# A change to a kernel

A Trainium2 kernel in Tile. Each change is traced through the code before it is run; then its result is given, and at the end why.

## The inputs

The reference program's inputs, by name, type and shape:

~~~text
L0_attn_x: float32 [32, 512, 256]
L0_attn_dn_g: float32 [256]
L0_attn_dn_b: float32 [256]
L0_attn_gates_w: float32 [256, 768]
L0_attn_gates_b: float32 [768]
L0_attn_lr_w: float32 [256, 1]
L0_attn_lr_b: float32 [1]
L0_attn_out_w: float32 [256, 256]
L0_attn_out_b: float32 [256]
L0_attn_mn_g: float32 [256]
L0_attn_mn_b: float32 [256]
L0_attn_w1: float32 [256, 256]
L0_attn_b1: float32 [256]
L0_attn_w2: float32 [256, 256]
L0_attn_b2: float32 [256]
L0_ffn_w_gate: int32 [768, 256]
L0_ffn_w_up: int32 [768, 256]
L0_ffn_w_down: int32 [256, 768]
~~~

## The kernel

This version passes the check below. Parts that the changes do not touch are left out, as marked.

~~~python
from contextlib import ExitStack
from itertools import chain
import concourse.bass as bass
import concourse.tile as tile
from concourse import mybir
from concourse.bass import ts
from concourse.masks import make_identity
from concourse._compat import with_exitstack
F32 = mybir.dt.float32
I32 = mybir.dt.int32
AF = mybir.ActivationFunctionType
ALU = mybir.AluOpType
AX = mybir.AxisListType
P = 128
B = 32
EPS = 1e-5
WSCALE = 1.0 / 127.0
@with_exitstack
def kernel_body(
    ctx: ExitStack,
    tc: tile.TileContext,
    x: bass.AP,
# ... lines 23 to 34 left out
    w2: bass.AP,
    b2: bass.AP,
    w_gate: bass.AP,
    w_up: bass.AP,
    w_down: bass.AP,
    out: bass.AP,
):
    nc = tc.nc
    N, T, C = x.shape
    HID = w_gate.shape[0]
    NT = T // P
    NF = C // P
    NH = HID // P
    NB = P // B
    LEAD = 8
    NS = 2
    PLAIN = 12
    PREPARE = 12 * 1024
    INVERT = 26 * 1024
    INVERT_FIRST = 15 * 1024
    const = ctx.enter_context(tc.tile_pool(name="const", bufs=1))
    ident = const.tile([P, P], F32)
    make_identity(nc, ident)
    half = const.tile([P, NS * NT], F32)
    nc.gpsimd.memset(half, 0.5)
    neghalf = const.tile([P, 2 * NT], F32)
    nc.gpsimd.memset(neghalf, -0.5)
    def zeros(shape, name):
        t = const.tile(shape, F32, name=name)
        nc.gpsimd.memset(t, 0.0)
        return t
    xparts = [zeros([P, NT, 3, B], f"xparts{i}") for i in range(NS)]
    wparts = [zeros([P, NT, 2, B], f"wparts{i}") for i in range(NS)]
    yfull = [zeros([P, NT, P], f"yfull{i}") for i in range(NS)]
    wk = ctx.enter_context(tc.tile_pool(name="wk", bufs=2))
    small = ctx.enter_context(tc.tile_pool(name="small", bufs=4))
    dram = ctx.enter_context(tc.tile_pool(name="dram", bufs=2, space=bass.MemoryType.DRAM))
    ps_a = ctx.enter_context(tc.tile_pool(name="ps_a", bufs=3, space=bass.MemoryType.PSUM))
    ps_x = ctx.enter_context(tc.tile_pool(name="ps_x", bufs=1, space=bass.MemoryType.PSUM))
    ps_f = ctx.enter_context(tc.tile_pool(name="ps_f", bufs=4, space=bass.MemoryType.PSUM))
    class Columns:
        def __init__(self, n):
            self.nq = P // (n * NT * NB)
            self.nc = B // self.nq
            self.unit = const.tile([P, self.nc, B], F32, name=f"unit{n}")
            first = small.tile([B, self.nc, B], F32, tag="unit", name=f"first{n}", bufs=2)
            nc.gpsimd.memset(first, 0.0)
            nc.gpsimd.affine_select(
                out=first, in_=first, pattern=[[-1, self.nc], [1, B]],
                compare_op=ALU.not_equal, fill=1.0, base=0, channel_multiplier=-self.nc,
            )
            row = dram.tile([self.nq, self.nc, B], F32, name=f"row{n}")
            nc.gpsimd.dma_start(row, first[: self.nq])
            nc.gpsimd.dma_start(
                self.unit, row.unsqueeze(0).to_broadcast([P // self.nq, self.nq, self.nc, B])
            )
    columns = Columns(NS)
    def load_x(n, dst):
        nc.sync.dma_start(dst, x[n].rearrange("(c p) d -> p c d", p=P))
    def big(name):
        return wk.tile([P, NT, C], F32, tag="a", name=name, bufs=6)
    def load_a(s):
        if s.a is None:
            s.a = big(f"a_{s.n}")
        load_x(s.n, s.a)
    sides = []
    class Side:
        def __init__(self, gen, weight, cols):
            self.gen, self.rate, self.owed = gen, weight / cols, 0.0
            self.over = False
            sides.append(self)
        def run(self, cols):
            self.owed += cols * self.rate
            while self.owed > 0.0 and not self.over:
                w = next(self.gen, self)
                self.over = w is self
                self.owed -= 1.0 if w is None or self.over else w
        def finish(self):
            for _ in self.gen:
                pass
            self.over = True
            if self in sides:
                sides.remove(self)
    def spend(cols):
        for side in sides:
            side.run(cols)
    def by_feature(src, name, queue):
        t = const.tile([P, src.shape[0] // P], F32, tag=name, name=name)
        queue.dma_start(t, src.rearrange("(c p) -> p c", p=P))
        return t
    def matrix(src, name):
        t = const.tile([P, src.shape[0] // P, src.shape[1]], F32, tag=name, name=name)
        nc.sync.dma_start(t, src.rearrange("(c p) o -> p c o", p=P))
        return t
    GC = 3 * C + 1
    LAST = P - 1
    CUTS = [(C, 2 * C), (0, C), (2 * C, GC)]
    wa = const.tile([P, NF, C], F32, name="wa")
    lT = const.tile([P, NF, C], F32, name="lT")
    rv = const.tile([P, NF, C], F32, name="rv")
    beside = ps_x.tile([P, 2, C], F32, name="beside")
    wl = beside[:, 0, :]
    growing = beside[:, 1, :].rearrange("p (c r) -> p c r", r=B)
    obrow = const.tile([P, C], F32, name="obrow")
    sel = const.tile([1, P], F32, name="sel")
    nc.gpsimd.memset(sel, 0.0)
    nc.gpsimd.memset(sel[:, LAST:P], 1.0)
    class Gates:
        def __init__(self, gw):
            self.gw = gw
            self.gb = wk.tile([1, GC], F32, tag="feat", name="gb", bufs=4)
            self.wlast = wk.tile([P, GC], F32, tag="feat", name="wlast", bufs=4)
            self.wt = [wk.tile([P, GC], F32, tag="dp", name=f"wt{f}") for f in range(NF)]
            self.load(*CUTS[0])
            self.dnb = by_feature(dn_b, "dnb", nc.sync)
            self.dng = by_feature(dn_g, "dng", nc.sync)
            self.glast = const.tile([P, 1], F32, name="glast")
            nc.sync.dma_start(self.glast, dn_g[C - 1 : C].partition_broadcast(P))
            self.put = wk.tile([P, NF, P], F32, tag="rhs", name="put", bufs=4)
            nc.gpsimd.memset(self.put, 0.0)
            nc.gpsimd.tensor_copy(self.put[:, :, LAST:P], self.dnb.unsqueeze(2))
        def load(self, lo_, hi_):
            top = min(hi_, 3 * C)
            for f in range(NF):
                nc.scalar.dma_start(
                    self.gw[f][:, lo_:top], gates_w[f * P : (f + 1) * P, lo_:top]
                )
            nc.scalar.dma_start(self.gb[:, lo_:top], gates_b[lo_:top].unsqueeze(0))
            nc.scalar.dma_start(
                self.wlast[:, lo_:top], gates_w[C - 1, lo_:top].partition_broadcast(P)
            )
            if hi_ > top:
                for f in range(NF):
                    nc.scalar.dma_start(self.gw[f][:, top:hi_], lr_w[f * P : (f + 1) * P, :])
                nc.scalar.dma_start(self.gb[:, top:hi_], lr_b.unsqueeze(0))
                nc.scalar.dma_start(
                    self.wlast[:, top:hi_], lr_w[C - 1].partition_broadcast(P)
                )
        def fold(self, lo_, hi_):
            cut = slice(lo_, hi_)
            pb = ps_f.tile([P, 512], F32, tag="mm", name=f"pbias_{lo_}")
            pb = pb[:, : hi_ - lo_]
            for f in range(NF):
                nc.tensor.matmul(
                    pb, lhsT=self.put[:, f, :], rhs=self.gw[f][:, cut],
                    start=(f == 0), stop=False,
                )
# ... lines 182 to 191 left out
            nc.vector.tensor_tensor(
                self.wt[NF - 1][:, cut], self.wt[NF - 1][:, cut], pb, ALU.add
            )
        def keys(self):
            self.fold(*CUTS[0])
            for f in range(NF):
                nc.scalar.copy(wa[:, f, :], self.wt[f][:, C : 2 * C])
        def scratch(self, name):
            self.rooms += 1
            return self.room[:, self.rooms - 1]
        def turned(self, lo_, name):
            dst = self.scratch(name)
            for o in range(NF):
                pt = ps_f.tile([P, 512], F32, tag="mm", name=f"p{name}_{o}")
                for f in range(NF):
                    nc.tensor.transpose(
                        pt[:, ts(f, P)], self.wt[f][:, lo_ + o * P : lo_ + (o + 1) * P], ident
                    )
                nc.scalar.copy(dst[:, o, :], pt[:, :C])
            return dst
        def product(self, dst, leftT, right, name):
            pp = ps_f.tile([P, NF, C], F32, tag="mm", name=f"p{name}")
            for m in range(NF):
                for o in range(NF):
                    nc.tensor.matmul(
                        pp[:, m, :], lhsT=leftT[:, o, ts(m, P)], rhs=right[:, o, :],
                        start=(o == 0), stop=(o == NF - 1),
                    )
            nc.scalar.copy(dst, pp)
        def rest(self):
            nc.vector.tensor_scalar(obrow, self.obs, ident[:, LAST:P], None, ALU.mult)
            self.fold(*CUTS[1])
            self.fold(*CUTS[2])
            kT_ = self.turned(C, "wkT")
            qT_ = self.turned(0, "wqT")
            vT_ = self.turned(2 * C, "wvT")
            self.product(lT, kT_, qT_, "lT")
            self.product(rv, vT_, self.ow, "rv")
            ones = wk.tile([P, P], F32, tag="wl", name="ones")
            nc.gpsimd.memset(ones, 1.0)
            spread_ = wk.tile([P, NF, P], F32, tag="rhs", name="spread", bufs=4)
            pl = ps_f.tile([P, C], F32, tag="mm", name="pwl")
            for f in range(NF):
                nc.vector.tensor_scalar(
                    spread_[:, f, :], ident, self.wt[f][:, 3 * C : GC], None, ALU.mult
                )
                nc.tensor.matmul(
                    pl[:, ts(f, P)], lhsT=ones, rhs=spread_[:, f, :], start=True, stop=True
                )
            nc.scalar.copy(wl, pl)
        def load_rest(self):
            self.load(*CUTS[1])
            self.load(*CUTS[2])
            self.room = wk.tile([P, NH, NF, C], F32, tag="hid", name="room")
            self.rooms = 0
            self.ow = self.scratch("ow")
            nc.scalar.dma_start(self.ow, out_w.rearrange("(c p) o -> p c o", p=P))
            self.obs = wk.tile([P, C], F32, tag="rhs", name="obs", bufs=4)
            nc.scalar.dma_start(self.obs, out_b.partition_broadcast(P))
    wgT = const.tile([P, NF, HID], F32, name="wgT")
    wuT = const.tile([P, NF, HID], F32, name="wuT")
    NP = NH // 2
    wdS = const.tile([P, NP, 7, P], F32, name="wdS")
    class Dequant:
        def __init__(self, src, name, tag, bufs, k):
            rows, self.cols = src.shape
            self.name, self.parts = name, []
            for r0 in range(0, rows // P, k):
                m = min(k, rows // P - r0)
                wi = wk.tile([P, m, self.cols], I32, tag=tag, name=f"{name}_i{r0}", bufs=bufs)
                self.parts.append((r0, m, wi))
            self.src = src
        def load(self):
            for r0, m, wi in self.parts:
                nc.sync.dma_start(
                    wi, self.src[r0 * P : (r0 + m) * P].rearrange("(r p) c -> p r c", p=P)
                )
        def scale(self):
            for r0, m, wi in self.parts:
                nc.gpsimd.tensor_scalar(wi.bitcast(F32), wi, WSCALE, None, ALU.mult)
        def turn(self, dst):
            for r0, m, wi in self.parts:
                wf = wi.bitcast(F32)
                for cc in range(self.cols // P):
                    pt = ps_f.tile([P, 512], F32, tag="mm", name=f"{self.name}_t{cc}_{r0}")
                    for r in range(m):
                        nc.tensor.transpose(pt[:, ts(r, P)], wf[:, r, ts(cc, P)], ident)
                    dst(cc, r0, m, pt[:, : m * P])
                    yield
    def whole_rows(dst):
        def put(cc, r0, m, pt):
            nc.scalar.copy(dst[:, cc, r0 * P : (r0 + m) * P], pt)
        return put
    class Combined:
        def __init__(self):
            self.b12 = wk.tile([P, NP, P], F32, tag="p", name="b12")
        def put(self, cc, r0, m, pt):
            j, k = cc // 2, cc % 2
            nc.scalar.copy(wdS[:, j, k, :], pt[:, :P])
            nc.scalar.copy(wdS[:, j, 6, :] if k else self.b12[:, j, :], pt[:, P:])
            if cc == NH - 1:
                b = lambda i: wdS[:, :, i, :]
                minus = lambda o, x, y: nc.gpsimd.tensor_tensor(o, x, y, ALU.subtract)
                minus(b(5), self.b12, b(0))
                minus(b(3), b(6), b(5))
                minus(b(4), b(6), self.b12)
                minus(b(2), b(1), b(3))
    def stats(src, tag):
        st = small.tile([P, NT, nc.vector.BN_STATS_DIM], F32, tag="bnst", name=f"bnst_{tag}")
        mv = small.tile([P, NT, nc.vector.BN_AGGR_DIM], F32, tag="bnmv", name=f"bnmv_{tag}")
        for c in range(NT):
            nc.vector.bn_stats(st[:, c, :], src[:, c, :])
            nc.vector.bn_aggr(mv[:, c, :], st[:, c, :])
            yield
        return mv
    def rsqrt(dst, src):
        nc.gpsimd.tensor_tensor(dst, src, neghalf[:, : src.shape[1]], ALU.pow)
    class Norm:
        def __init__(self, src, tag):
            self.src, self.tag = src, tag
            self.st = small.tile(
                [P, NT, nc.vector.BN_STATS_DIM], F32, tag="bnst", name=f"bnst_{tag}"
            )
            self.mv = small.tile(
                [P, NT, nc.vector.BN_AGGR_DIM], F32, tag="bnmv", name=f"bnmv_{tag}"
            )
        def measure(self, c):
            for i in (c, c + 1):
                nc.vector.bn_stats(self.st[:, i, :], self.src[:, i, :])
            for i in (c, c + 1):
                nc.vector.bn_aggr(self.mv[:, i, :], self.st[:, i, :])
            if c + 2 == NT:
                ve = small.tile([P, NT], F32, tag="ve", name=f"ve_{self.tag}")
                nc.vector.tensor_scalar(ve, self.mv[:, :, 1], EPS, None, ALU.add)
                self.r = small.tile([P, NT], F32, tag="r", name=f"r_{self.tag}")
                rsqrt(self.r, ve)
                nm = small.tile([P, NT], F32, tag="nmn", name=f"nmn_{self.tag}")
                nc.vector.tensor_scalar(nm, self.mv[:, :, 0], -1.0, None, ALU.mult)
                self.mr = small.tile([P, NT], F32, tag="mr", name=f"mr_{self.tag}")
                nc.gpsimd.tensor_tensor(self.mr, nm, self.r, ALU.mult)
        def apply(self, c, dst):
            nc.scalar.activation(
                dst, self.src[:, c, :], AF.Identity,
                bias=self.mr[:, c : c + 1], scale=self.r[:, c : c + 1],
            )
    def grouped(m):
        return m.rearrange("p (g c i) -> p g c i", g=NB, c=NT)
    def natural(m):
        return m.rearrange("p (c g i) -> p g c i", g=NB, c=NT)
    def to_features(src, dst, tag, plain=False):
        for f in range(NF):
            pt = ps_f.tile([P, 512], F32, tag="mm", name=f"tp_{tag}_{f}")
            for c in range(NT):
                nc.tensor.transpose(pt[:, ts(c, P)], src[:, c, ts(f, P)], ident)
            if plain:
                nc.scalar.copy(dst[:, f, :], pt)
            else:
                nc.scalar.copy(grouped(dst[:, f, :]), natural(pt))
        spend(T)
    class Turn:
        def __init__(self, tag):
            self.tag = tag
            self.blocks = wk.tile([P, NF * NB, NT, B], F32, tag="turn", name=f"turn_{tag}")
            self.plain = self.blocks.rearrange("p q c i -> p (q c i)").rearrange(
                "p (c d) -> p c d", c=NT
            )
        def chunk(self, src, c):
            nc.vector.transpose(self.blocks[:, :, c, :], src)
        def send(self):
            self.way = dram.tile(
                [NF * NB, B, NB, P], F32, tag="way", name=f"way_{self.tag}", bufs=4
            )
            for g in range(NB):
                nc.sync.dma_start(
                    self.way[:, :, g, :].rearrange("q i t -> i q t"),
                    self.blocks[g * B : (g + 1) * B].rearrange("i q c t -> i q (c t)"),
                )
        def fetch(self, dst):
            nc.sync.dma_start(dst, self.way.rearrange("(f q) i g t -> (q i) f (g t)", f=NF))
    def spread(m):
        return m.unsqueeze(1).to_broadcast([P, NT, P])
    class Seq:
        def __init__(self, n):
            self.n = n
            self.a = None
    def normalized(s):
        n = s.n
        mv = yield from stats(s.a, f"a{n}")
        vv = small.tile([P, 2, NT], F32, tag="vv", name=f"vv_{n}")
        nc.vector.tensor_scalar(vv[:, 0, :], mv[:, :, 1], EPS, None, ALU.add)
        nc.vector.scalar_tensor_tensor(
            out=vv[:, 1, :], in0=vv[:, 0, :], scalar=EPS, in1=mv[:, :, 1],
            op0=ALU.mult, op1=ALU.add,
        )
        rr = small.tile([P, 2, NT], F32, tag="rr", name=f"rr_{n}")
        rsqrt(rr.rearrange("p a t -> p (a t)"), vv.rearrange("p a t -> p (a t)"))
        nm = small.tile([P, NT], F32, tag="nm", name=f"nm_{n}")
        nc.vector.tensor_scalar(nm, mv[:, :, 0], -1.0, None, ALU.mult)
        yield
        left = small.tile([P, NT], F32, tag="left", name=f"left_{n}")
        for c in range(NT):
            nc.scalar.activation(
                s.a[:, c, :], s.a[:, c, :], AF.Identity, bias=nm[:, c : c + 1], scale=1.0,
                accum_out=left[:, c : c + 1],
            )
            yield
        nc.vector.tensor_scalar(left, left, 1.0 / C, None, ALU.mult)
        both = small.tile([P, NT], F32, tag="both", name=f"both_{n}")
        nc.vector.tensor_tensor(both, rr[:, 0, :], rr[:, 1, :], ALU.mult)
        s.r2 = small.tile([P, 2, NT], F32, tag="r2", name=f"r2_{n}", bufs=5)
        nc.vector.tensor_tensor(
            s.r2, vv, both.unsqueeze(1).to_broadcast([P, 2, NT]), ALU.mult
        )
        s.hlast = small.tile([P, NT, 1], F32, tag="hlast", name=f"hlast_{n}", bufs=5)
        for c in range(NT):
            nc.vector.tensor_scalar(
                s.a[:, c, :], s.a[:, c, :], left[:, c : c + 1], rr[:, 0, c : c + 1],
                ALU.subtract, ALU.mult,
            )
            nc.gpsimd.tensor_copy(s.hlast[:, c, :], s.a[:, c, C - 1 : C])
            nc.gpsimd.tensor_copy(s.a[:, c, C - 1 : C], s.r2[:, 1, c : c + 1])
            yield
        if n // NS == 1:
            s.ag = wk.tile([P, NF, T], F32, tag="aT", name=f"ag_{n}")
        else:
            s.ag = wk.tile([P, NF, T], F32, tag="feat", name=f"ag_{n}", bufs=4)
        if n >= 2 * NS:
            t = Turn(f"a{n}")
            for c in range(NT):
                t.chunk(s.a[:, c, :], c)
                yield
            t.send()
            for _ in range(4):
                yield
            t.fetch(s.ag)
        yield
    def rates(s):
        n = s.n
        s.lr = small.tile([P, NT], F32, tag="lr", name=f"lr_{n}", bufs=5)
        for c in range(NT):
            junk = wk.tile([P, C], F32, tag="junk", name=f"jl_{n}_{c}", bufs=1)
            nc.vector.tensor_tensor_reduce(
                out=junk, in0=s.a[:, c, :], in1=wl, scale=1.0, scalar=0.0,
                op0=ALU.mult, op1=ALU.add, accum_out=s.lr[:, c : c + 1],
            )
            yield
        nc.vector.tensor_tensor(s.lr, s.lr, s.r2[:, 0, :], ALU.mult)
        yield
    def to_keys(s):
        to_features(s.a, s.ag, f"a{s.n}", plain=True)
    def keys(s, o):
        n = s.n
        if o == 0:
            s.kT = wk.tile([P, NF, T], F32, tag="ka", name=f"kT_{n}")
        pk = ps_a.tile([P, 512], F32, tag="mm", name=f"pk_{n}_{o}")
# ... lines 447 to 456 left out
    def in_order(s):
        if s.n < 2 * NS:
            s.aT = s.ag
            return
        s.aT = wk.tile([P, NF, T], F32, tag="aT", name=f"aT_{s.n}")
        for f in range(NF):
            nc.scalar.copy(natural(s.aT[:, f, :]), grouped(s.ag[:, f, :]))
    def gram(s, j):
        n = s.n
        if j == 0:
            s.gd = wk.tile([P, NT, P], F32, tag="gd", name=f"gd_{n}", bufs=2)
            s.go = {}
        w = (NT - j) * P
        pg = ps_a.tile([P, 512], F32, tag="mm", name=f"pg_{n}_{j}")
# ... lines 471 to 476 left out
        if j < NT - 1:
            s.go[j] = wk.tile([P, w - P], F32, tag=f"go{j}", name=f"go_{n}_{j}", bufs=2)
            nc.scalar.copy(s.go[j], pg[:, P:w])
        spend(NF * w)
    def give(s, given):
        s.gs = wk.tile([P, NT, 2, B], F32, tag="gs", name=f"gs_{s.n}")
        second = s.gd.rearrange("p b (a h r) -> p b a h r", h=2, r=B)[:, :, :, 1, :]
        nc.scalar.copy(s.gs, second)
        s.gs = s.gs.rearrange("p b a r -> p b (a r)")
        for i in range(NB):
            rows = slice(i * B, (i + 1) * B)
            nc.sync.dma_start(
                given[:, i, : B * B].rearrange("b (r c) -> r b c", c=B), s.gd[rows, :, rows]
            )
    def norms(g, given, seqs):
        ss = small.tile([P, NS, NT], F32, tag="ss", name=f"ss_{g}", bufs=2)
# ... lines 493 to 498 left out
        kn = small.tile([P, NS, NT], F32, tag="kn", name=f"kn_{g}", bufs=2)
        nc.gpsimd.tensor_tensor(
            kn.rearrange("p s t -> p (s t)"), ss.rearrange("p s t -> p (s t)"), half, ALU.pow
        )
        yield 4
        for slot, s in enumerate(seqs):
            s.kn = kn[:, slot, :]
            nc.vector.tensor_tensor(s.kn, s.kn, s.r2[:, 0, :], ALU.mult)
        yield
    def invert(g, given, seqs):
        blocks = wk.tile([P, B, B], F32, tag="blocks", name=f"blocks_{g}", bufs=1)
        n, nq, ncol = len(seqs), columns.nq, columns.nc
        nc.sync.dma_start(
            blocks,
            given.rearrange("s b i e -> (s b i) e")[:, : B * B].unsqueeze(1).to_broadcast(
                [n * NT * NB, nq, B * B]
            ),
# ... lines 516 to 520 left out
        few = ps_a.tile([P, 4, P], F32, tag="mm", name=f"few_{g}")
# ... lines 522 to 524 left out
        nc.vector.tensor_tensor(
            blocks, blocks, ndi.unsqueeze(2).to_broadcast([P, B, B]), ALU.mult
        )
        work = lambda name: wk.tile([P, ncol, 2, B], F32, tag="xt", name=f"{name}_{g}")
# ... lines 529 to 531 left out
        above = ps_a.tile([P, B // 2, B], F32, tag="mm", name=f"above_{g}")
        nc.vector.tensor_tensor(
            above, even, kept.unsqueeze(2).to_broadcast([P, B // 2, B]), ALU.mult
        )
        nc.vector.tensor_tensor(odd, odd, above, ALU.add)
        nc.vector.memset(diag, 1.0)
        nc.vector.memset(under, 0.0)
# ... lines 539 to 542 left out
        else:
            xc = ps_a.tile([P, ncol, B], F32, tag="mm", name="growing_0")
        over = lambda m: m.unsqueeze(1).to_broadcast([P, ncol, B // 2])
        own = work("own").rearrange("p c a r -> p a c r")[:, :, :, : B // 2]
        nc.vector.tensor_tensor(xc[:, :, 0::2], columns.unit[:, :, 0::2], over(di[:, 0::2]), ALU.mult)
        nc.vector.tensor_tensor(own[:, 0], columns.unit[:, :, 0::2], over(di[:, 0::2]), ALU.mult)
        nc.vector.tensor_tensor(own[:, 0], own[:, 0], over(kept), ALU.mult)
        nc.vector.tensor_tensor(xc[:, :, 1::2], columns.unit[:, :, 1::2], over(di[:, 1::2]), ALU.mult)
        nc.vector.tensor_tensor(xc[:, :, 1::2], xc[:, :, 1::2], own[:, 0], ALU.add)
        yield 2 * B
        for i in range(2, B, 2):
            t = work(f"xt_{i}")
            w = i + 2
            nc.vector.tensor_tensor(
                t[:, :, :, :w],
                xc[:, :, :w].unsqueeze(2).to_broadcast([P, ncol, 2, w]),
                blocks[:, i : i + 2, :w].unsqueeze(1).to_broadcast([P, ncol, 2, w]),
                ALU.mult,
            )
            nc.vector.tensor_reduce(
                xc[:, :, i : i + 2], t[:, :, :, :w], axis=AX.X, op=ALU.add
            )
            yield 2 * (B + i)
        done = wk.tile([P, ncol, B], F32, tag="xc", name=f"xc_{g}")
        (nc.scalar.copy if g else nc.vector.tensor_copy)(done, xc)
        found = dram.tile([n, NT, NB, B, B], F32, tag=f"found{n}", name=f"found_{g}")
# ... lines 569 to 572 left out
        for k, s in enumerate(seqs):
            s.yb = wk.tile([P, NT, B], F32, tag="yb", name=f"yb_{s.n}")
            nc.sync.dma_start(s.yb, found[k].rearrange("b i c r -> (i c) b r"))
        for k, s in enumerate(seqs):
            for i in range(NB):
                mine = slice(i * B, (i + 1) * B)
# ... lines 579 to 581 left out
    def merge(s):
# ... lines 583 to 588 left out
        s.rhs = wk.tile([P, C], F32, tag="rhs", name=f"rhs_{n}_0", bufs=4)
        nc.vector.tensor_scalar(s.rhs, s.a[:, 0, :], s.kn[:, 0:1], None, ALU.mult)
        yield
        pw = ps_a.tile([P, NT, 2, B], F32, tag="mm", name=f"pw_{n}_32")
# ... lines 593 to 601 left out
        py = ps_a.tile([P, NT, B], F32, tag="mm", name=f"py_{n}_32")
# ... lines 603 to 611 left out
        pw = ps_a.tile([P, NT, 2, B], F32, tag="mm", name=f"pw_{n}_64")
# ... lines 613 to 617 left out
        wl_ = wk.tile([P, NT, 2 * B], F32, tag="wl", name=f"wl_{n}")
# ... lines 619 to 621 left out
        )
        nc.gpsimd.memset(x[quarter[1], :, 0, :], 0.0)
        yield
        py = ps_a.tile([P, NT, 2 * B], F32, tag="mm", name=f"py_{n}_64")
# ... lines 626 to 632 left out
    def solve(s):
# ... lines 634 to 636 left out
        p_ = wk.tile([P, NT - 1, C], F32, tag="p", name=f"p_{n}")
        s.dp = wk.tile([P, NT, C], F32, tag="dp", name=f"dp_{n}")
        for i in range(NT):
            if i == 0:
                rhs = s.rhs
            else:
                rhs = wk.tile([P, C], F32, tag="rhs", name=f"rhs_{n}_{i}", bufs=4)
                pr = ps_a.tile([P, C], F32, tag="mm", name=f"pr_{n}_{i}")
# ... lines 645 to 654 left out
            pu = ps_a.tile([P, C], F32, tag="mm", name=f"pu_{n}_{i}")
# ... lines 656 to 660 left out
    def contract(s, lhs, rhs, nk, name):
        s.pp = ps_a.tile([P, NF, C], F32, tag="mm", name=f"p{name}_{s.n}")
        for o in range(NF):
            for c in range(nk):
                nc.tensor.matmul(
                    s.pp[:, o, :], lhsT=lhs[:, c, ts(o, P)], rhs=rhs[:, c, :],
                    start=(c == 0), stop=(c == nk - 1),
                )
            spend(nk * C)
            yield
    def gather(s):
        yield from contract(s, s.dp, s.a, NT, "f")
        s.fT = wk.tile([P, NF, C], F32, tag="fz", name=f"fT_{s.n}", bufs=4)
        nc.scalar.copy(s.fT, s.pp)
        nc.gpsimd.tensor_copy(s.a[:, :, C - 1 : C], s.hlast)
    def through_values(s):
        yield from contract(s, s.fT, rv, NF, "z")
        s.z = wk.tile([P, NF, C], F32, tag="fz", name=f"z_{s.n}", bufs=4)
        nc.scalar.copy(s.z, s.pp)
    def through_keys(s):
        yield from contract(s, lT, s.z, NF, "m")
        s.m = wk.tile([P, NF, C], F32, tag="fz", name=f"m_{s.n}", bufs=4)
        nc.scalar.copy(s.m[:, : NF - 1, :], s.pp[:, : NF - 1, :])
        nc.vector.tensor_tensor(s.m[:, NF - 1, :], s.pp[:, NF - 1, :], obrow, ALU.add)
    class Project:
        def __init__(self, ps, acc, srcT, w, nk, tag, factor=None):
            self.ps, self.acc, self.srcT, self.w, self.nk, self.tag = ps, acc, srcT, w, nk, tag
            self.factor = factor
        def step(self, c):
            if c % 2 == 0:
                self.po = self.ps.tile([P, 2, C], F32, tag="mm", name=f"po_{self.tag}_{c}")
            for f in range(self.nk):
                src = self.srcT[f] if isinstance(self.srcT, list) else self.srcT[:, f, :]
                nc.tensor.matmul(
                    self.po[:, c % 2, :], lhsT=src[:, ts(c, P)], rhs=self.w[:, f, :],
                    start=(f == 0), stop=(f == self.nk - 1),
                )
            if self.factor is not None and c % 2 == 1:
                for i in (c - 1, c):
                    nc.vector.scalar_tensor_tensor(
                        out=self.acc[:, i, :], in0=self.po[:, i % 2, :],
                        scalar=self.factor[:, i : i + 1], in1=self.acc[:, i, :],
                        op0=ALU.mult, op1=ALU.add,
                    )
            elif c % 2 == 1:
                both = self.acc[:, c - 1 : c + 1, :]
                nc.vector.tensor_tensor(both, both, self.po, ALU.add)
            spend(self.nk * C)
    def answer(s):
        pr = Project(ps_a, s.a, s.aT, s.m, NF, f"d{s.n}", s.r2[:, 0, :])
        s.norm = Norm(s.a, f"m{s.n}")
        for c in range(NT):
            pr.step(c)
            if c % 2 == 1:
                s.norm.measure(c - 1)
    def by_tensor(s, stage):
        return s.n < NS or (stage == "f" and s.n >= N - NS)
    def normed(s, stage):
        t = Turn(f"{stage}{s.n}")
        s.turn = t
        if by_tensor(s, stage):
            for c in range(NT):
                s.norm.apply(c, t.plain[:, c, :])
            return
        for c in range(NT):
            h = wk.tile([P, C], F32, tag="h", name=f"h_{stage}{s.n}_{c}", bufs=3)
            s.norm.apply(c, h)
            t.chunk(h, c)
        t.send()
    def turned(s, stage):
        s.hT = wk.tile([P, NF, T], F32, tag="feat", name=f"hT_{stage}{s.n}", bufs=4)
        if by_tensor(s, stage):
            to_features(s.turn.plain, s.hT, f"{stage}{s.n}")
        else:
            s.turn.fetch(s.hT)
    def fetch_residual(s):
        s.xt = wk.tile([P, NT, C], F32, tag="x", name=f"x_{s.n}")
        load_x(s.n, s.xt)
        nc.gpsimd.tensor_tensor(
            s.xt, s.xt, b2s.unsqueeze(1).to_broadcast([P, NT, C]), ALU.add
        )
    def residual(s):
        s.acc = s.a
        nc.vector.tensor_tensor(s.acc, s.acc, s.xt, ALU.add)
    def mlp_in(s, o):
        n = s.n
        if o == 0:
            s.act = wk.tile([P, NF, T], F32, tag="ka", name=f"act_{n}")
        pa = ps_f.tile([P, 512], F32, tag="mm", name=f"pa_{n}_{o}")
        for f in range(NF):
            nc.tensor.matmul(
                pa, lhsT=w1s[:, f, ts(o, P)], rhs=s.hT[:, f, :],
                start=(f == 0), stop=(f == NF - 1),
            )
        for c in range(0, NT, NT // 2):
            some = slice(c, c + NT // 2)
            nc.scalar.activation(
                natural(s.act[:, o, :])[:, :, some], grouped(pa)[:, :, some], AF.Relu,
                bias=b1s[:, o : o + 1], scale=1.0,
            )
        spend(NF * 512)
    def mlp_out(s, half_):
        if half_ == 0:
            s.project = Project(ps_f, s.acc, s.act, w2s, NF, f"m{s.n}")
            s.norm = Norm(s.acc, f"f{s.n}")
        for c in (2 * half_, 2 * half_ + 1):
            s.project.step(c)
        s.norm.measure(2 * half_)
    def gated(seqs):
        for s in seqs:
            s.hid = wk.tile([P, NH, T], F32, tag="hid", name=f"hid_{s.n}")
            for o in range(NH):
                g = s.hid[:, o, :]
                for name, w in ("gate", wgT), ("up", wuT):
                    pp = ps_f.tile([P, 512], F32, tag="mm", name=f"p{name}_{s.n}_{o}")
                    for f in range(NF):
                        nc.tensor.matmul(
                            pp, lhsT=w[:, f, ts(o, P)], rhs=s.hT[:, f, :],
                            start=(f == 0), stop=(f == NF - 1),
# ... lines 780 to 787 left out
    class Down:
        def __init__(self, s, half_):
            self.s, self.half = s, half_
            both = s.hid.rearrange("p (j k) (h i t) -> p j k h i t", k=2, i=2, t=P)
            self.A = {(i, k): both[:, :, k, half_, i, :] for i in range(2) for k in range(2)}
            self.acc = s.acc[:, 2 * half_ : 2 * half_ + 2, :]
        def products(self, po, todo):
            for i, block, slot in todo:
                for j in range(NP):
                    nc.tensor.matmul(
                        po[:, i, :], lhsT=self.A[block][:, j, :], rhs=wdS[:, j, slot, :],
                        start=(j == 0), stop=(j == NP - 1),
                    )
                spend(NP * P)
        def plain(self):
            name = f"{self.s.n}_{self.half}"
            po = ps_f.tile([P, 4, P], F32, tag="mm", name=f"po_x_{name}")
            self.products(po, [(0, (0, 0), 0), (1, (0, 1), 1), (2, (1, 1), 2)])
            self.e = wk.tile([P, P], F32, tag="e", name=f"e_{name}", bufs=4)
            nc.scalar.copy(self.e, po[:, 0, :])
            x = wk.tile([P, 2, P], F32, tag="x2", name=f"x2_{name}")
            nc.scalar.copy(x, po[:, 1:3, :])
            first = self.acc[:, :, :P]
            A = self.A
            nc.gpsimd.tensor_tensor(A[1, 0], A[1, 0], A[1, 1], ALU.add)
            nc.gpsimd.tensor_tensor(A[0, 0], A[1, 0], A[0, 0], ALU.subtract)
            nc.gpsimd.tensor_tensor(A[0, 1], A[0, 1], A[0, 0], ALU.subtract)
            nc.gpsimd.tensor_tensor(A[1, 1], A[1, 1], A[0, 0], ALU.subtract)
            nc.gpsimd.tensor_tensor(first, first, x, ALU.add)
        def combined(self):
            name = f"{self.s.n}_{self.half}"
            po = ps_f.tile([P, 4, P], F32, tag="mm", name=f"po_y_{name}")
            self.products(po, [(0, (0, 0), 3), (2, (1, 0), 5), (3, (0, 1), 6), (1, (1, 1), 4)])
            w = wk.tile([P, 3, P], F32, tag="uv", name=f"uv_{name}", bufs=1)
            acc, flat = self.acc, self.acc.rearrange("p c d -> p (c d)")
            twice = lambda m: m.unsqueeze(1).to_broadcast([P, 2, P])
            add = lambda o, x, y: nc.vector.tensor_tensor(o, x, y, ALU.add)
            add(w[:, 0, :], self.e, po[:, 0, :])
            add(w[:, 1:3, :], twice(w[:, 0, :]), twice(po[:, 1, :]))
            add(acc[:, :, P:], acc[:, :, P:], twice(po[:, 2, :]))
            add(acc[:, 0, P:], acc[:, 0, P:], po[:, 3, :])
            nc.gpsimd.tensor_tensor(acc[:, 0, :P], acc[:, 0, :P], self.e, ALU.add)
            nc.gpsimd.tensor_tensor(
                flat[:, P:], flat[:, P:], w.rearrange("p b d -> p (b d)"), ALU.add
            )
        def store(self):
            nc.sync.dma_start(
                out[self.s.n, self.half * 2 * P : (self.half + 1) * 2 * P].rearrange(
                    "(c p) d -> p c d", p=P
                ),
                self.acc,
            )
    def downs(seqs):
        return [Down(s, h) for s in seqs for h in range(NT // 2)]
    n_pairs = N // NS
    pairs = [[Seq(g * NS + i) for i in range(NS)] for g in range(n_pairs)]
    def prepare(seqs):
        for s in seqs:
            yield from normalized(s)
    def solution(seqs):
        gens = [solve(s) for s in seqs]
        while gens:
            for gen in list(gens):
                if next(gen, gens) is gens:
                    gens.remove(gen)
            yield
    def new_given(g):
        return dram.tile([NS, NT, NB, B * B + B], F32, tag="given", name=f"given_{g}")
    def grams(s):
        for j in range(NT):
            gram(s, j)
    def begun(seqs, given):
        gens = norms(seqs[0].n, given, seqs), invert(seqs[0].n, given, seqs)
        for gen in gens[::-1]:
            next(gen)
        return gens
    def middle(old, rest):
        one, two = old
        first = [d.plain for d in rest]
        second = [d.combined for d in rest]
        todo = lambda steps: [step() for step in steps]
        todo(first[:2])
        residual(one)
        todo(first[2:3])
        mlp_in(one, 0)
        mlp_in(one, 1)
        todo(first[3:])
        residual(two)
        mlp_out(one, 0)
        mlp_out(one, 1)
        mlp_in(two, 0)
        mlp_in(two, 1)
        todo(second[:1])
        normed(one, "f")
        mlp_out(two, 0)
        mlp_out(two, 1)
        todo(second[1:2])
        turned(one, "f")
        todo(second[2:3])
        normed(two, "f")
        todo(second[3:])
        return [d.store for d in rest]
    def last_middle(old, rest):
        one, two = old
        residual(one)
        rest[0].combined()
        mlp_in(one, 0)
        mlp_in(one, 1)
        residual(two)
        rest[1].combined()
        mlp_out(one, 0)
        mlp_out(one, 1)
        mlp_in(two, 0)
        mlp_in(two, 1)
        normed(one, "f")
        rest[2].combined()
        mlp_out(two, 0)
        mlp_out(two, 1)
        turned(one, "f")
        normed(two, "f")
        rest[3].combined()
        for d in rest:
            d.store()
    def first_values(seqs, following, norms_, inverse, given):
        one, two = seqs
        for _ in normalized(following[1]):
            pass
        gates.rest()
        for _ in inverse:
            pass
        for _ in norms_:
            pass
        for d, _ in quantized:
            d.scale()
        for s in following:
            to_keys(s)
            for o in range(NF):
                keys(s, o)
            in_order(s)
        pb = ps_f.tile([P, NF], F32, tag="mm", name="pb1")
        for o in range(NF):
            for f in range(NF):
                nc.tensor.matmul(
                    pb[:, o : o + 1], lhsT=w1s[:, f, ts(o, P)], rhs=mnb[:, f : f + 1],
                    start=(f == 0), stop=(f == NF - 1),
                )
        nc.vector.tensor_tensor(b1s, b1s, pb, ALU.add)
        for f in range(NF):
            nc.vector.tensor_scalar(w1s[:, f, :], w1s[:, f, :], mng[:, f : f + 1], None, ALU.mult)
        turns = [d.turn(dst) for d, dst in quantized]
        for turn in turns[:2]:
            for _ in turn:
                pass
        turns = turns[2]
        for s in seqs:
            for _ in rates(s):
                pass
        for _ in solution(seqs):
            next(turns, None)
        for _ in turns:
            pass
        for s in seqs:
            fetch_residual(s)
        whole = lambda gen: [None for _ in gen]
        whole(gather(one))
        whole(gather(two))
        gram(following[0], 0)
        whole(through_values(one))
        gram(following[0], 1)
        whole(through_values(two))
        gram(following[0], 2)
        whole(through_keys(one))
        gram(following[0], 3)
        give(following[0], given[0])
        answer(one)
        whole(through_keys(two))
        normed(one, "m")
        answer(two)
        gram(following[1], 0)
        turned(one, "m")
        gram(following[1], 1)
        normed(two, "m")
        gram(following[1], 2)
        gram(following[1], 3)
        give(following[1], given[1])
        for s in following:
            for _ in rates(s):
                pass
        return begun(following, given)
    def values_phase(seqs, following, prep, given, downs_left):
        one, two = seqs
        for s in seqs:
            fetch_residual(s)
        whole = lambda gen: [None for _ in gen]
        if not following:
            units = iter(downs_left)
            whole(gather(one))
            whole(gather(two))
            whole(through_values(one))
            next(units).plain()
            whole(through_keys(one))
            whole(through_values(two))
            answer(one)
            whole(through_keys(two))
            normed(one, "m")
            next(units).plain()
            turned(one, "m")
            answer(two)
            normed(two, "m")
            next(units).plain()
            next(units).plain()
            turned(two, "m")
            return
        a, b = following
        rest_ = chain(*[rates(s) for s in following])
        some = lambda n: [next(rest_, None) for _ in range(n)]
        whole(gather(one))
        prep.finish()
        some(2)
        whole(gather(two))
        some(2)
        whole(through_values(one))
        keys(a, 0)
        whole(through_values(two))
        keys(a, 1)
        some(3)
        whole(through_keys(one))
        grams(a)
        give(a, given[0])
        whole(through_keys(two))
        answer(one)
        in_order(a)
        keys(b, 0)
        keys(b, 1)
        normed(one, "m")
        answer(two)
        in_order(b)
        some(3)
        grams(b)
        give(b, given[1])
        turned(one, "m")
        sides_ = begun(following, given)
        normed(two, "m")
        some(2)
        return sides_
    with tc.manual_schedule(engines={
        mybir.EngineType.PE, mybir.EngineType.DVE, mybir.EngineType.Activation, mybir.EngineType.SP
    }):
        first = pairs[0]
        gw = [wk.tile([P, GC], F32, tag="a", name=f"gw{f}", bufs=6) for f in range(NF)]
        quantized = [
            (Dequant(w_down, "wd", "hid", 2, 2), Combined().put),
            (Dequant(w_gate, "wg", "turn", 2, 4), whole_rows(wgT)),
            (Dequant(w_up, "wu", "x", 2, 4), whole_rows(wuT)),
        ]
        load_a(first[0])
        gates = Gates(gw)
        load_a(first[1])
        gates.load_rest()
        for s in pairs[1]:
            load_a(s)
        w1s = matrix(w1, "w1s")
        w2s = matrix(w2, "w2s")
        b1s = by_feature(b1, "b1s", nc.scalar)
        mng = by_feature(mn_g, "mng", nc.scalar)
        mnb = by_feature(mn_b, "mnb", nc.scalar)
        b2s = const.tile([P, C], F32, name="b2s")
        nc.scalar.dma_start(b2s, b2.partition_broadcast(P))
        for _ in normalized(first[0]):
            pass
        to_keys(first[0])
        gates.keys()
        for _ in normalized(first[1]):
            pass
        given = new_given(0)
        for i, s in enumerate(first):
            if i:
                to_keys(s)
                for _ in normalized(pairs[1][0]):
                    pass
            for o in range(NF):
                keys(s, o)
            in_order(s)
            grams(s)
            give(s, given[i])
        norms_, inverse = begun(first, given)
        for d, _ in quantized:
            d.load()
        older = old = None
        for g in range(n_pairs):
            new = pairs[g]
            following = pairs[g + 1] if g + 1 < n_pairs else None
            prep = None
            if not old:
                given = new_given(1)
                begun_ = first_values(new, following, norms_, inverse, given)
            else:
                rest = downs(older) if older else []
                turned(old[1], "m")
                kn_side = Side(begun_[0], 10, 16 * 1024)
                inv_side = Side(
                    begun_[1], B * (4 + 3 * B // 2),
                    INVERT if older else INVERT_FIRST,
# ... lines 1091 to 1119 left out
        for i, _ in enumerate(work):
            if i == 5:
                turned(old[1], "f")
            if i in (3 * NH, 3 * NH + 2):
                rest.append(Down(old[0], len(rest)))
                rest[-1].plain()
# ... lines 1126 to 1131 left out
_PARTS = ['x', 'dn_g', 'dn_b', 'gates_w', 'gates_b', 'lr_w', 'lr_b', 'out_w', 'out_b', 'mn_g', 'mn_b', 'w1', 'b1', 'w2', 'b2']
_INS = ['L0_attn_' + p for p in _PARTS] + ['L0_ffn_w_gate', 'L0_ffn_w_up', 'L0_ffn_w_down']
_OUTS = [((32, 512, 256), 'float32')]
def kernel(**inputs):
# ... lines 1136 to 1142 left out
    for name in _INS:
        a = _np.ascontiguousarray(inputs[name])
        arrays[f"in_{name}_dram"] = a
        args.append(nc.dram_tensor(f"in_{name}_dram", a.shape, _mybir.dt.from_np(a.dtype), kind="ExternalInput").ap())
    for i, (shape, dtype) in enumerate(_OUTS):
        dt = _mybir.dt.from_np(_np.dtype(dtype))
        args.append(nc.dram_tensor(f"out_{i}_dram", shape, dt, kind="ExternalOutput").ap())
# ... lines 1150 to 1155 left out
~~~

## The check

Each version is built for the chip and then run in the instruction-level simulator with its race detector on. The run must end, and the outputs must be finite and agree with the reference within bounds. A version can fail by a data race, a semaphore race, a deadlock, NaN or inf, wrong values, a read of memory that it has not written, or a refusal by the build. The simulator fills memory that was never written with NaN and refuses most reads of bytes that still belong to an earlier tile. Tile gives a tile its slot at its first write; tiles of one tag take their slots in the order in which the code first writes them, while other ready work may be reordered; a deadlock over slots is found when the kernel is built. The race detector takes semaphore waits and drains, with what follows from them, as order. Queue order serves between TensorE's matmuls and transposes, except in the row-tile case below; on another engine it does not order a compute instruction's write after an earlier compute instruction's read, whatever the distance. It also counts as data races, when nothing orders them, two engines on one PSUM bank and 32-partition quadrant, reads included; two matmuls from different row tiles of one tiling mode into one bank and quadrant; and two Pool instructions in which different Q7 cores both read or both write the same 16 partitions, the cores being counted from each operand's start partition. A wait on an engine's compute instruction covers its earlier compute instructions. Most reads of SBUF or PSUM bytes last written under another tensor's name are refused, padding included.

## Change 1, to the kernel above

~~~diff
--- before.py
+++ after.py
@@ -721,27 +721,30 @@
         if by_tensor(s, stage):
             for c in range(NT):
                 s.norm.apply(c, t.plain[:, c, :])
+            if stage == "m":
+                residual(s)
             return
         for c in range(NT):
             h = wk.tile([P, C], F32, tag="h", name=f"h_{stage}{s.n}_{c}", bufs=3)
             s.norm.apply(c, h)
             t.chunk(h, c)
         t.send()
+        if stage == "m":
+            residual(s)
     def turned(s, stage):
         s.hT = wk.tile([P, NF, T], F32, tag="feat", name=f"hT_{stage}{s.n}", bufs=4)
         if by_tensor(s, stage):
             to_features(s.turn.plain, s.hT, f"{stage}{s.n}")
         else:
             s.turn.fetch(s.hT)
-    def fetch_residual(s):
-        s.xt = wk.tile([P, NT, C], F32, tag="x", name=f"x_{s.n}")
-        load_x(s.n, s.xt)
-        nc.gpsimd.tensor_tensor(
-            s.xt, s.xt, b2s.unsqueeze(1).to_broadcast([P, NT, C]), ALU.add
-        )
     def residual(s):
         s.acc = s.a
-        nc.vector.tensor_tensor(s.acc, s.acc, s.xt, ALU.add)
+        nc.gpsimd.dma_start(
+            s.acc, x[s.n].rearrange("(c p) d -> p c d", p=P), accum_op=ALU.add
+        )
+        nc.gpsimd.dma_start(
+            s.acc, b2.unsqueeze(0).unsqueeze(0).to_broadcast([P, NT, C]), accum_op=ALU.add
+        )
     def mlp_in(s, o):
         n = s.n
         if o == 0:
@@ -867,12 +870,10 @@
         second = [d.combined for d in rest]
         todo = lambda steps: [step() for step in steps]
         todo(first[:2])
-        residual(one)
         todo(first[2:3])
         mlp_in(one, 0)
         mlp_in(one, 1)
         todo(first[3:])
-        residual(two)
         mlp_out(one, 0)
         mlp_out(one, 1)
         mlp_in(two, 0)
@@ -889,11 +890,9 @@
         return [d.store for d in rest]
     def last_middle(old, rest):
         one, two = old
-        residual(one)
         rest[0].combined()
         mlp_in(one, 0)
         mlp_in(one, 1)
-        residual(two)
         rest[1].combined()
         mlp_out(one, 0)
         mlp_out(one, 1)
@@ -946,8 +945,6 @@
             next(turns, None)
         for _ in turns:
             pass
-        for s in seqs:
-            fetch_residual(s)
         whole = lambda gen: [None for _ in gen]
         whole(gather(one))
         whole(gather(two))
@@ -976,8 +973,6 @@
         return begun(following, given)
     def values_phase(seqs, following, prep, given, downs_left):
         one, two = seqs
-        for s in seqs:
-            fetch_residual(s)
         whole = lambda gen: [None for _ in gen]
         if not following:
             units = iter(downs_left)
@@ -1038,7 +1033,7 @@
         quantized = [
             (Dequant(w_down, "wd", "hid", 2, 2), Combined().put),
             (Dequant(w_gate, "wg", "turn", 2, 4), whole_rows(wgT)),
-            (Dequant(w_up, "wu", "x", 2, 4), whole_rows(wuT)),
+            (Dequant(w_up, "wu", "ka", 2, 4), whole_rows(wuT)),
         ]
         load_a(first[0])
         gates = Gates(gw)
@@ -1051,8 +1046,6 @@
         b1s = by_feature(b1, "b1s", nc.scalar)
         mng = by_feature(mn_g, "mng", nc.scalar)
         mnb = by_feature(mn_b, "mnb", nc.scalar)
-        b2s = const.tile([P, C], F32, name="b2s")
-        nc.scalar.dma_start(b2s, b2.partition_broadcast(P))
         for _ in normalized(first[0]):
             pass
         to_keys(first[0])
~~~

### Trace

1. The diff in order.
 - `normed`: for stage "m", `residual(s)` is called after the applies, in both the tensor branch and the Turn branch.
 - `fetch_residual` goes: the tile of tag "x", the load of `x[n]`, and the GpSimd add of `b2s`.
 - `residual`: the VectorE add becomes two GpSimd-queue DMAs with `accum_op=ALU.add` into `s.a`. One is from `x[s.n]`, the other from `b2` broadcast over [P, NT, C].
 - `middle` and `last_middle`: the `residual` calls go.
 - `first_values` and `values_phase`: the `fetch_residual` calls go.
 - `quantized`: `w_up` moves from tag "x" to tag "ka", 2 buffers.
 - Setup: the `b2s` tile and its load go.

2. `residual` in `normed`: do the accumulates hit `s.a` before the norm has read it? `self.src[:, c, :]` is `s.a`, read by four ScalarE activations earlier in the code. `measure` also reads it, on VectorE, inside `answer`, before `normed`. Each DMA writes the whole of `s.a`, so Tile's tracking gives a write-after-read wait on those readers. Closed by the tracked tile access.

3. Two accumulating DMAs follow each other on the same bytes. The Trainium skill's DMA page warns that an accumulate reads its destination and writes it later, so another write in between is lost, and that queue order is no substitute for the completion semaphore. Both DMAs name `s.acc`, one tracked tile, so the second has a write-after-write dependency on the first and Tile emits the wait on its completion. Accumulate is allowed only on the GpSimd queue by the same page, and both are `nc.gpsimd`, float32 to float32, with no cast. The destination is [P, 4, 256] with each element named once; the repeated `b2` elements are in the source. Closed.

4. Values: formerly `s.a + (x + b2)`, now `(s.a + x) + b2`, a difference of rounding only. `mlp_out` accumulates into `s.acc`, set in `residual`, which `normed(s, "m")` now runs earlier than `mlp_out`. `normed(s, "f")` does not call it again. In `first_values`, `normed(one, "m")` comes after `answer(one)`, so the added x does not enter `po` or the norm. `gather` has already restored column C-1 from `s.hlast`. For a printed path where the old `residual` came first, `middle` and `last_middle` both run after `normed(·, "m")`. Closed.

5. Removed names: `s.xt` and `b2s` occur in the printed lines only in removed code. Among the removed waits are those of the VectorE add on the xt load and the GpSimd add; both producers are gone too. Inside `residual`, `x` is the kernel argument, as in `load_x`. Some lines of the driver loop are left out, so a further use there cannot be checked.

6. Tag "ka": who uses it? `keys` has `s.kT = wk.tile([P, NF, T], F32, tag="ka", ...)` and `mlp_in` has `s.act`, same tag. No bufs is given, so the pool's 2 applies. The size is 2·512·4 = 4096 bytes. The first `w_up` part is [P, 4, 256] I32, also 4096 bytes, and the second is smaller, so the slots fit. The question is lifetime.

7. The order of first writes in "ka", by the code. `Dequant.__init__` only makes the tiles; they are first written in `load`.
 - Start loop: `keys(first[0], o)` gives kT_0, and `keys(first[1], o)` gives kT_1. Slots 0 and 1 are taken.
 - After `begun(first, given)`: `for d, _ in quantized: d.load()`. The `w_up` parts take the next places. With NH = 6 there are two, wu_i0 and wu_i4, going into slots 0 and 1 once kT_0 and kT_1 are released. Their readers come before this point (the reading lines in `gram` are left out).
 - `first_values`: `to_keys(s)` and then `keys(s, o)` for `following`, giving kT_2 and kT_3, which come after the `w_up` parts in the tag.

8. When is wu_i0 released? Its accessors are the load, `d.scale()` on GpSimd, and the transposes in `turn`. In `first_values` the scale precedes the keys. The transposes belong to `turns[2]`, advanced only in `for _ in solution(seqs): next(turns, None)` and the drain after it. Both come after the whole `for s in following:` loop. So kT_2 needs wu_i0's slot, and wu_i0 is freed only by transposes coded after kT_2.

9. Could the scheduler issue those transposes ahead? The block is `tc.manual_schedule` with PE, DVE, Activation and SP named, so these engines follow the code order. On PE the transposes of wu come behind the keys matmuls of pairs[1], behind `pb1`, and behind all the transposes of wd and wg. Those last are evacuated by `nc.scalar.copy` on ScalarE out of `ps_f`, 4 buffers. The lines of `keys` that fill kT are left out; whichever of the listed engines fills it stands at kT_2 without a slot. The `pk` tiles come from `ps_a` with 3 buffers, and four are made (2 sequences × NF = 2), so PE is held there too if the pk evacuation is what is blocked. Then `gram(following[0], 0)` also reads the keys, later still. Nothing printed frees wu_i0 before kT_2.

10. Does the number of parts matter? NH ≥ 4 follows from four `scratch` calls on `room`. With one part (NH = 4) the sequence is kT_0, kT_1, wu, kT_2, kT_3. kT_2 takes kT_1's old slot, and kT_3 then needs wu's, or kT_2's. kT_2 is read by `gram(following[0], ...)`, after the turns, and wu by the turns themselves, so kT_3 is stuck likewise. With two parts kT_2 is stuck already. More than two parts could not all be loaded into 2 slots, even under the old tag.

11. Contrast with the former tag "x": its next tile was xt from `fetch_residual`, coded after `for _ in turns: pass`, so the `w_up` parts had been fully transposed before their slots were asked for. The "turn" tag of `w_gate` is not met early either: pairs[1] has n = 2, 3, below `2 * NS` = 4, so `normalized` makes no Turn there.

12. Weighing: the accumulating DMAs close by tracked dependencies on `s.a`. The retagging closes a cycle of kT_2 (or kT_3) waiting on the release of a `w_up` tile, whose transposes stand behind the keys on in-order engines. It does not depend on timing and is met in the slot assignment while building, before any run. The forecast is a deadlock over slots. The remaining doubt is the unseen lines of `keys`.

Verdict before the run: it deadlocks (chance of passing: 4 in 100).

### Result

The version deadlocked.

~~~text
DeadlockException: Deadlock detected!
Tile kT_2_624 (needed by I-628, InstTensorCopy from kernel.py::455) is waiting for a slot of tag 'ka' of pool 'wk' (bufs=2); all of that tag's slots are held by wu_i0_124, wu_i4_125.
If the tiles on a line above must be live at the same time, raise bufs= for their tag or give some of them another tag.
  line 1143, in kernel: with _tile.TileContext(nc) as tc:
~~~

## Trying a fix

Steps 7 to 9 found it. The message's kT_2_624 lacks one of the 2 buffers of tag 'ka', held by wu_i0_124 and wu_i4_125. A repair needs slots whose next taker is coded after `turns`; tag "a" has gw0 and gw1's, whose last printed reads are in `gates.rest()`.

~~~diff
--- before.py
+++ after.py
@@ -1034,5 +1034,5 @@
             (Dequant(w_down, "wd", "hid", 2, 2), Combined().put),
             (Dequant(w_gate, "wg", "turn", 2, 4), whole_rows(wgT)),
-            (Dequant(w_up, "wu", "ka", 2, 4), whole_rows(wuT)),
+            (Dequant(w_up, "wu", "a", 6, 4), whole_rows(wuT)),
         ]
         load_a(first[0])
~~~

Tag "a" is filled by gw0, gw1 and a_0 to a_3. The two parts fit the slots gw0 and gw1 leave after `gates.rest()`, which needs no SP transfer coded after the `w_up` loads. kT_2 then meets only kT_0 and kT_1. The next tiles of "a" are likely pairs[2]'s, loaded in left-out lines after `first_values`. The new risks are that placement and a fault in the accumulating DMAs that the deadlock hid; both look smaller than the gain. Chance of passing: 83 in 100.

The patched version passed the check.

The run confirms that tag "a" can hold the two `w_up` parts and that nothing the deadlock hid fails the check; the patched version was not run on a chip. The patch cures the fault and keeps the whole aim of the change. It gives up an overlap: the `w_up` loads now wait for the folds in `gates.rest()` to release the `gw` tiles. Tag "x" was another place, at the price of its space.

## Why change 1 failed

The rule that decides is Tile's: tiles of one tag are first written in code order, and a slot passes on only after its holder's last use. A cycle closes when the holder's last use cannot run until the next taker of its slot has been written, as on engines held to code order where that use stands behind instructions that wait for the taker. Before the change tag "x" protected these lines, because its next tile, the one of `fetch_residual`, was coded after `for _ in turns: pass`.

On a chip. The build stops while the instructions are being ordered, so no program exists and nothing reaches a chip.

The trace in hindsight. Steps 7 to 9 decided it and hold: the order of first writes in "ka", the late transposes of the `w_up` parts, and the engines scheduled by hand.

The two parts named in the message confirm step 7's count. Step 9 left open which engine fills the keys; the message shows a tensor copy at line 455, among the left-out lines.

The failing build took neither the accumulating DMAs nor the removal of `b2s` to the simulator. The patched version leaves both as the change made them and passed, so the simulator accepts the order that steps 2 to 4 relied on.

To carry over. When a tile is moved to another pool tag, list that tag's tiles in the order of first writes and check that the last use of each tile can run without waiting, through engine order, data or other slots, for the tile that takes its slot. A last use coded before that tile's first write is the simple case; one coded after it needs this check.
